# A change to a kernel

A Trainium2 kernel in raw Bass. Each change is traced through the code before it is run; then its result is given, and at the end why.

## The inputs

From the reference program:

~~~python
kernel_name = 'mk_adaln_d1_jaxref_r8_9622e4'
~~~

The reference program's inputs, by name, type and shape:

~~~text
L0_attn_input: float32 [8, 512, 128]
L0_attn_qkv: float32 [128, 3, 16, 64]
L0_attn_q_bias: float32 [16, 64]
L0_attn_positional: float32 [32, 16, 64]
L0_attn_out_kernel: float32 [1024, 128]
L0_attn_out_bias: float32 [128]
L0_ffn_Wg: float32 [128, 16]
L0_ffn_bg: float32 [16]
L0_ffn_W1: float32 [16, 128, 512]
L0_ffn_b1: float32 [16, 512]
L0_ffn_W2: float32 [16, 512, 128]
L0_ffn_b2: float32 [16, 128]
L0_c: float32 [8, 128]
L0_wmod: float32 [128, 768]
~~~

## The kernel

This version passes the check below. Parts that the changes do not touch are left out, as marked.

~~~python
from contextlib import ExitStack
import numpy as np
import concourse.bass as bass
from concourse import mybir
F32 = mybir.dt.float32
F32R = mybir.dt.float32r
BF16 = mybir.dt.bfloat16
U32 = mybir.dt.uint32
ALU = mybir.AluOpType
ACT = mybir.ActivationFunctionType
AX = mybir.AxisListType
P = 128
B, S, D = 8, 512, 128
HEADS, HD, FREQS = 16, 64, 32
PAIRS = HEADS // 2
NJ = B * PAIRS
TILES = B * S // P
QT = S // P
E, FF = 16, 512
CAP = B * S // E
NB = FF // P
ST = CAP // P
EPS = 1e-5
C_QKV = (3.0 * D * HD * HEADS) ** -0.25
C_OUT = (HEADS * HD * D) ** -0.25
NEG = -1e30
BIG = 3e38
WP = 2 * P + P
# ... lines 29 to 38 left out
V_FIRST = [(0, 0), (0, 3), (0, 1), (0, 2)]
V_OF = [(0, 0, 3)] + [(0, 1, t) for t in range(4)] + [(1, 0, t) for t in range(3)]
WALL = 3 * P + 2 * FREQS
# ... lines 42 to 44 left out
def program(nc, x_d, xt_d, wall_d, wv_d, cols_d, wo_d, bo_d, wg_d, bg_d, w1_d, w2_d, b2_d, wmod_d,
            consts_d, ktab_d, iota_d, out_d):
    ctx = ExitStack()
    with ctx:
        def sb(name, shape, dt=F32):
            return ctx.enter_context(nc.sbuf_tensor(name, shape, dt))
        def sem(name):
            return ctx.enter_context(nc.semaphore(name))
        x = sb("x", [P, TILES, D])
        modb = sb("modb", [P, B, 3, D])
        whi = sb("whi", [P, PAIRS, WP], F32R)
        wlo = sb("wlo", [P, PAIRS, WP], F32R)
        wvhi = sb("wvhi", [P, HEADS * HD], F32R)
        wvlo = sb("wvlo", [P, HEADS * HD], F32R)
        raw = sb("raw", [P, PAIRS * WALL + HEADS * HD])
        wall = raw[:, 0:PAIRS * WALL].rearrange("p (a w) -> p a w", a=PAIRS)
        wv = raw[:, PAIRS * WALL:]
# ... lines 62 to 64 left out
        consts = sb("consts", [P, 128 + 512 + 512 + 16 + 128 + TILES])
        ident = consts[:, 0:128]
# ... lines 67 to 71 left out
        smallT = sb("smallT", [P, 96])
# ... lines 73 to 76 left out
        silu = sb("silu", [P, 4, B])
        mrow = sb("mrow", [B, 3, D])
        gtmp = sb("gtmp", [P, 2, B])
        modT = sb("modT", [P, 5, B])
        stats = sb("stats", [P, 2, QT, 6])
        mom = sb("mom", [P, 2, QT, 2])
        rstd = sb("rstd", [P, 2, QT])
        vare = sb("vare", [P, 2, QT])
        mhalf = sb("mhalf", [P, QT])
        hn = sb("hn", [P, S])
        vhi = sb("vhi", [P, S], F32R)
        vlo = sb("vlo", [P, S], F32R)
# ... lines 89 to 96 left out
        h2T = sb("h2T", [P, S])
        wgc = sb("wgc", [P, B, 2 * E])
        c0 = sb("c0", [P, B, E])
        bga = sb("bga", [P, B])
        xh = sb("xh", [P, QT, D])
        xn = sb("xn", [P, QT, D])
# ... lines 103 to 110 left out
        ones16 = sb("ones16", [P, P], BF16)
        qx = sb("qx", [P, 2, S])
        qhi = sb("qhi", [P, 2, S - P], F32R)
        qlo = sb("qlo", [P, 2, S - P], F32R)
        kx = sb("kx", [P, 2, P])
        khi = sb("khi", [P, 2, S], F32R)
        klo = sb("klo", [P, 2, S], F32R)
# ... lines 118 to 142 left out
        bank = [ctx.enter_context(nc.psum_tensor(f"bank{i}", [P, 512], F32)) for i in range(8)]
        scb, trb, prb, otb, opb = bank[0:2], bank[2:4], bank[4:6], bank[6], bank[7]
        free = [*trb, *prb, *scb]
        xtb = prb[1]
        half_o = [otb, scb[1]]
        V_INTO = [opb, prb[1], trb[0], trb[1]]
# ... lines 149 to 155 stand in the diff
                 "xlh iota oneh h2h h2l lim nml tok xl0 xl1 xl2 xl3 xl4 thr w0 w1 w2 w3 w4 w5 w6 w7 w1h w1l tx xt xl hm hr ym y yi ysc0 ysc1 ysc2 ysc3").split()
# ... lines 157 to 167 left out
        def waits(eng, *pairs):
            for name, value in pairs:
                wait(eng, name, value)
# ... lines 171 to 173 left out
        def q_cols(a0, a1, h):
            return (slice(None), slice(a0, a1), slice(h * P, h * P + HD))
        def q_raw(a0, a1, h):
            return (slice(None), slice(a0, a1), slice(h * HD, (h + 1) * HD))
        def g_of(tile, a0, a1):
# ... lines 179 to 185 stand in the diff
        def one(tile, b, *rest):
            return tile[(slice(None), bass.ds(b, 1)) + rest]
# ... lines 188 to 192 left out
        def _(sp):
# ... lines 194 to 201 stand in the diff
            sp.dma_start(wv, wv_d).then_inc(s["w_v"], 16)
            sp.dma_start(wall[:, 4:PAIRS, :], wall_d[:, 4:PAIRS, :]).then_inc(s["wall2"], 16)
# ... lines 204 to 211 stand in the diff
                    .then_inc(s[f"w{slot}"], 16)
# ... lines 213 to 218 left out
            def rows_of(e):
                return xbuf.rearrange("(e t p) w -> e p t w", p=P, t=ST)[e]
            def early_rows(e):
                sp.dma_start(slots[:, e, :, 0:D], rows_of(e)[:, :, 0:D]).then_inc(s["xlh"], 16)
            def other_columns(e):
# ... lines 224 to 230 stand in the diff
                    sp.wait_ge(s["mrow"], 16)
                    sp.dma_start(modb[:, :, :, :].rearrange("p b a d -> p (b a d)"),
                                 mod_dram.rearrange("(o b) w -> o (b w)", o=1).to_broadcast([P, B * 3 * D]))\
                        .then_inc(s["modb"], 16)
                    sp.wait_ge(s["zero"], 2)
# ... lines 236 to 247 stand in the diff
                    store(b)
# ... lines 249 to 283 left out
        def _(gp):
            def root(i, n, added=False):
                gp.wait_ge(s["pch"], 1)
                if not added:
                    gp.wait_ge(s[f"rst{i + 1}"], n)
                    gp.tensor_scalar(vare[:, i, :], mom[:, i, :, 1], EPS, None, ALU.add).then_inc(s[f"va{i + 1}"], 1)
                gp.wait_ge(s[f"va{i + 1}"], n)
                gp.tensor_tensor(rstd[:, i, :], vare[:, i, :], mhalf[:, :], ALU.pow).then_inc(s[f"rs{i + 1}"], 1)
# ... lines 292 to 307 stand in the diff
                half = n & 1
                waits(gp, ("pch", 1), ("vhi", n + 1), ("vlo", n + 1))
# ... lines 310 to 314 left out
                gp.tensor_tensor(vlo[:, :], hn[:, :], vhi[:, :], ALU.subtract).then_inc(s["vlo"], 1)
            def biased(b):
                waits(gp, ("xtl", 16 * b), ("bga", 1))
                gp.tensor_scalar(h2T[:, :], h2T[:, :], bga[:, b - 1:b], None, ALU.add).then_inc(s["xtb"], 1)
# ... lines 319 to 346 left out
            def low_q(j, h):
                waits(gp, ("pch", 1), ("qh", 2 * j + h + 1))
                gp.tensor_tensor(qlo[:, h, :], qx[:, h, P:S], qhi[:, h, :], ALU.subtract).then_inc(s["ql"], 1)
            def divide(j, par, h, *others):
                waits(gp, ("pch", 1), ("rc", 2 * j + h + 1), *others)
                for q in range(QT):
                    part = prob[:, par, h, QOFF[q]:QOFF[q] + P * (q + 1)]
                    end = gp.tensor_scalar(part, part, rsum[:, par, 4 * h + q:4 * h + q + 1], 1.0,
                                           ALU.mult, ALU.mult)
                end.then_inc(s["nm"], 1)
# ... lines 357 to 367 stand in the diff
                        if a in (5, 6):
# ... lines 369 to 387 left out
                    if not (last and a == PAIRS - 1):
                        low_q(j + 1, 0)
                    if last and a == PAIRS - 1:
# ... lines 391 to 401 stand in the diff
            modulate_last()
# ... lines 403 to 406 left out
            def expert(e, r):
                waits(gp, ("pch", 1), ("yi", e + 1))
                for t in range(ST):
                    gp.wait_ge(s["y"], ST * e + t + 1)
                    gp.indirect_dma_start(out=out_d.rearrange("b s d -> (b s) d"),
                                          out_offset=bass.IndirectOffsetOnAxis(ap=yidx[:, r, t:t + 1], axis=0),
                                          in_=ye[r][:, t, :], in_offset=None,
                                          bounds_check=B * S - 1, oob_is_err=False).then_inc(s[f"ysc{r}"], 16)
            for e in range(E):
                expert(e, e % 4)
            for r in range(4):
# ... lines 418 to 427 stand in the diff
                act.activation(g_of(whi, a0, a1), g_mm(a0, a1), ACT.Copy).then_inc(s[name], 1)
            def bias_g(a0, a1, after):
# ... lines 430 to 438 stand in the diff
            act.wait_ge(s["small"], 16)
            act.activation(silu[:, 0, :], smallT[:, 8:16], ACT.Exp, scale=-1.0).then_inc(s["e_silu"], 1)
            act.activation(qbias[0:HD, :, :], smallT[0:HD, 80:96].rearrange("p (h a) -> p h a", h=2), ACT.Copy,
                           scale=1.0 / C_QKV).then_inc(s["bias"], 1)
            act.wait_ge(s["wall0"], 16)
            act.activation(whi[:, 0, 0:2 * P].rearrange("p (h c) -> p h c", h=2)[:, :, 0:HD],
# ... lines 445 to 465 stand in the diff
                act.activation(qhi[:, h, :], qx[:, h, P:S], ACT.Copy).then_inc(s["qh"], 1)
            def evac_v(n, source, g, t):
# ... lines 468 to 484 stand in the diff
                if k == 3:
                    high_wq(4, PAIRS, 1)
# ... lines 487 to 536 left out
            def step(j, par, b, a, first, last):
                before, after = not (first and a == 0), not (last and a == PAIRS - 1)
                high_q(j, 1)
                for k in range(8):
# ... lines 541 to 564 left out
                    if k == 6 and a == 4 and not first:
                        gates(b)
                if after:
# ... lines 568 to 573 stand in the diff
            def high_wq(a0, a1, h):
# ... lines 575 to 592 stand in the diff
                act.activation(w1hi[:, r % 2, :, :], w1[:, r, :, :], ACT.Copy).then_inc(s["w1h"], 1)
# ... lines 594 to 623 left out
        def _(pe):
            def w_table(a0, a1):
                for a in range(a0, a1):
                    last = pe.matmul(g_mm(a, a + 1), wall[:, a, 2 * P:3 * P],
                                     wall[:, a, 3 * P:WALL].rearrange("p (h o f) -> p h o f", h=2, o=1)
                                     .to_broadcast([P, 2, 2, FREQS]), start=True, stop=True)
                last.then_inc(s["wg_mm"], 1)
            def b_table(a0, a1):
                for h in range(2):
                    for a in range(a0, a1):
                        for i in range(2):
                            last = pe.matmul(b_mm(a0)[i * FREQS:(i + 1) * FREQS, h, a:a + 1],
                                             wall[:, a, 3 * P + h * FREQS:3 * P + (h + 1) * FREQS],
                                             smallT[:, a:a + 1], start=True, stop=True)
                last.then_inc(s["wg_mm"], 1)
# ... lines 639 to 650 stand in the diff
                for i, m in enumerate(sections):
                    last = pe.matmul(out[:, i * B:(i + 1) * B], wmod[:, m, :], silu[:, 3, :], start=True, stop=True)
# ... lines 653 to 670 stand in the diff
                else:
                    hi, lo = (t[:, bass.ds(n & 1, 1), :].rearrange("p a s -> p (a s)") for t in (hhi, hlo))
                for i, (w, h) in enumerate(((whi, hi), (whi, lo), (wlo, hi))):
# ... lines 674 to 682 stand in the diff
                        pe.wait_ge(s["hld"], 2 * (n + 1))
                else:
                    wait(pe, "ve", ve)
                project(prb[h][:, :], a, slice(h * P, (h + 1) * P), n, "qp")
# ... lines 687 to 692 stand in the diff
                    last = pe.matmul(out[:, :], h[:, rows], w[:, cols], start=(i == 0), stop=(i == 2))
# ... lines 694 to 701 stand in the diff
                out = scb[k % 2][:, 0:P * (q + 1)]
# ... lines 703 to 783 left out
            def turn(b, first, last):
# ... lines 785 to 802 stand in the diff
                if first and m in range(1, 5):
# ... lines 804 to 817 stand in the diff
                        project_q(j + 1, n, m, 0)
                    if before and k in TURN:
                        transposes(j - 1, 1 - par, *divmod(TURN.index(k), 3))
                    if before and k == 1 and not (last and V_OF[a][0]):
# ... lines 822 to 830 stand in the diff
                        project_out(j - 2, (a - 2) % PAIRS)
                    if (a, k) == (2, 4) and not last:
                        pe.wait_ge(s["ve"], j + 4)
# ... lines 834 to 843 left out
                        first_step(k)
# ... lines 845 to 851 stand in the diff
                    if a == 2 and not last:
                        pe.wait_ge(s["hn"], b + 2)
                    if a in (1, 3, 4, 5) and not first:
                        pe.wait_ge(s[("x2", None, "le", "lge", "prx")[a - 1]], b)
# ... lines 856 to 874 stand in the diff
                              start=True, stop=True)
# ... lines 876 to 984 left out
# ... lines 985 to 997 stand in the diff
                for q in range(QT):
                    end = dve.bn_aggr(mom[:, i, q, :], stats[:, i, q, :])
                end.then_inc(s[f"rst{i + 1}"], 1)
            def add_eps(i, n):
                dve.wait_ge(s[f"rst{i + 1}"], n)
                dve.tensor_scalar(vare[:, i, :], mom[:, i, :, 1], EPS, None, ALU.add).then_inc(s[f"va{i + 1}"], 1)
            def x_of(n, q):
                return x[:, bass.ds(n * QT + q, 1), :].rearrange("p a d -> p (a d)")
            def stats1(n, tiles=range(QT)):
                for q in tiles:
                    end = stats_of(0, q, x_of(n, q))
                if q == QT - 1:
                    end.then_inc(s["st1"], 1)
                    dve.wait_ge(s["st1"], n + 1)
            def xhat1(n, tiles=range(QT)):
                dve.wait_ge(s["rs1"], n + 1)
                for q in tiles:
                    end = dve.tensor_scalar(xn[:, q, :], x_of(n, q), mom[:, 0, q, 0:1], rstd[:, 0, q:q + 1],
                                            ALU.subtract, ALU.mult)
                if q == QT - 1:
                    end.then_inc(s["xn"], 1)
# ... lines 1019 to 1028 stand in the diff
                                  ALU.subtract).then_inc(s["wlo"], 1)
            def low_g(a0, a1, source, after, name):
# ... lines 1031 to 1058 stand in the diff
                waits(dve, ("consts", 16), ("sc", 8 * j + k + 1), ("ex", 8 * j + k - 3))
                dve.tensor_tensor_reduce(out=srow[:, k % 4, 0:w], in0=scb[k % 2][:, 0:w], in1=mask[:, S - w:S],
                                         scale=-1.0, scalar=BIG, op0=ALU.add, op1=ALU.min,
# ... lines 1062 to 1066 left out
            def recip(j, par, h):
                dve.wait_ge(s["ex"], 8 * j + 4 * h + 4)
                dve.reciprocal(rsum[:, par, 4 * h:4 * h + 4], sums[:, par, 4 * h:4 * h + 4]).then_inc(s["rc"], 1)
            def evac_q(j, a, h):
                dve.wait_ge(s["qp"], 2 * j + h + 1)
# ... lines 1072 to 1079 stand in the diff
                dve.scalar_tensor_tensor(olo[:, :], otb[:, :], C_QKV * C_OUT, ohi[:, :], ALU.mult, ALU.subtract)\
# ... lines 1081 to 1186 left out
            def rows_low():
                dve.wait_ge(s["h2h"], 2)
                dve.tensor_tensor(h2lo, row[:, :, 0:D], h2hi, ALU.subtract).then_inc(s["h2l"], 1)
# ... lines 1190 to 1196 stand in the diff
                        dve.tensor_tensor(spread(scaled[:, half * B * E:(half + 1) * B * E]),
# ... lines 1198 to 1207 left out
                dve.tensor_scalar(bga[:, :], modT[:, 4, :], bo[:, 0:1], None, ALU.mult).then_inc(s["bga"], 1)
            def modulation(i):
                if i == 0:
                    dve.wait_ge(s["mev"], 1)
                    dve.tensor_copy(upper16[:, :], upper).then_inc(s["zero"], 1)
# ... lines 1213 to 1219 left out
                else:
                    link(dve.tensor_scalar(size, size, 0.25, None, ALU.max))
# ... lines 1222 to 1236 stand in the diff
                if (a, k) == (1, 3):
# ... lines 1238 to 1262 left out
            def step(j, par, b, a, first, last):
                before, after = not (first and a == 0), not (last and a == PAIRS - 1)
                for k in range(8):
# ... lines 1266 to 1272 left out
                    if k == KLO:
# ... lines 1274 to 1285 stand in the diff
                            evac_q(j + 1, (a + 1) % PAIRS, 0)
# ... lines 1287 to 1299 left out
            def low_wo():
# ... lines 1301 to 1324 stand in the diff
                dve.wait_ge(s["w1h"], e + 1)
# ... lines 1326 to 1329 left out
            def divide_last():
                dve.wait_ge(s["rc"], 2 * NJ)
                for q in range(QT):
                    part = prob[:, 1, 1, QOFF[q]:QOFF[q] + P * (q + 1)]
                    end = dve.tensor_scalar(part, part, rsum[:, 1, 4 + q:5 + q], None, ALU.mult)
# ... lines 1335 to 1409 left out
    consts = np.concatenate([np.eye(P), causal, qtab, desc, upper, token], axis=1)
# ... lines 1411 to 1418 left out
    wall = np.concatenate([q, k, q.transpose(2, 1, 0), post.reshape(P, PAIRS, 2 * FREQS)], axis=2)
    qb = i["L0_attn_q_bias"].reshape(PAIRS, 2, HD)
    heads = np.zeros((P, 2, PAIRS), np.float32)
# ... lines 1422 to 1436 left out
    consts, ktab, iota = host_constants()
# ... lines 1438 to 1446 left out
~~~

## The check

Each version is built for the chip and then run in the instruction-level simulator with its race detector on. The run must end, and the outputs must be finite and agree with the reference within bounds. A version can fail by a data race, a semaphore race, a deadlock, NaN or inf, wrong values, a read of memory that it has not written, or a refusal by the build. The simulator fills memory that was never written with NaN and refuses most reads of bytes that still belong to an earlier tile.

## Change 1, to the kernel above

~~~diff
--- before.py
+++ after.py
@@ -149,7 +149,7 @@
         xbuf = nc.dram_tensor("xbuf", [E * CAP, RW], F32).ap()
         mod_dram = nc.dram_tensor("mod_rows", [B, 3 * D], F32).ap()
         names = ("ident consts open small wall0 wall1 wall2 w_v ktab kxt wlq x0 x1 wmod wmodb misc b2 wo zero "
-                 "e_silu silu wg_mm bias xtl xtb bga scr csum wgc fhi flo whi wlo wlo_k mod_mm modT mev mrow modb gates "
+                 "e_silu silu wg_mm bias klt klp flp x0b xr st0 rst0 va0 rs0 xn0 t_x0 hn0 vh0 ql0 kx0 whp modR xtl xtb bga scr csum wgc fhi flo whi wlo wlo_k mod_mm modT mev mrow modb gates "
                  "st1 st2 rst1 rs1 xn t_x hn vhi vlo hld wv qh ql kl kt wos ol x2t t_a t_s nmr "
                  "sc tt ex rc nm tr evA evB pv oe qp qe kp ke vp ve op "
                  "dch pch va1 va2 x2 rst2 rs2 xh h2a h2 lt le lg lge lm lex oh gate gg pre prx idx scat filled x2st "
@@ -179,7 +179,7 @@
             return tile[:, a0:a1, 0:2 * P].rearrange("p a (h c) -> p a h c", h=2)[:, :, :, HD:P]
         def g_mm(a0, a1):
             i = a0 // 4
-            into = scb[1] if a0 == 0 else trb[i]
+            into = (scb[1] if a0 == 0 else trb[0], opb)[i]
             return into[:, (a0 - 4 * i) * P:(a1 - 4 * i) * P].rearrange("p (a h w) -> p a h w", h=2, w=HD)
         def b_mm(a0):
             return (prb[1] if a0 == 0 else otb)[HD:P, 480:496].rearrange("p (h a) -> p h a", h=2)
@@ -194,8 +194,8 @@
             sp.dma_start(x[:, 0:2, :], x_d[:, 0:2, :]).then_inc(s["x0"], 16)
             sp.dma_start(smallT[:, :], cols_d).then_inc(s["small"], 16)
             sp.dma_start(ident, consts_d[:, 0:128]).then_inc(s["ident"], 16)
+            sp.dma_start(consts[:, 512:], consts_d[:, 128:]).then_inc(s["consts"], 16)
             sp.dma_start(h2T[HD:P, :], ktab_d).then_inc(s["ktab"], 16)
-            sp.dma_start(consts[:, 512:], consts_d[:, 128:]).then_inc(s["consts"], 16)
             for h in range(2):
                 sp.dma_start(kx[HD:P, h, :], ktab_d[:, 0:P]).then_inc(s["kxt"], 16)
             sp.dma_start(wall[:, 1:4, :], wall_d[:, 1:4, :]).then_inc(s["wall1"], 16)
@@ -204,8 +204,9 @@
             sp.dma_start(bo[:, :], bo_d.rearrange("(p a) -> p a", a=1)).then_inc(s["misc"], 16)
             sp.dma_start(wg[:, :], wg_d).then_inc(s["misc"], 16)
             sp.dma_start(bg[:, :], bg_d.rearrange("(a n) -> a n", a=1).to_broadcast([P, E])).then_inc(s["misc"], 16)
-            sp.dma_start(x[:, QT:TILES, :], x_d[:, QT:TILES, :]).then_inc(s["x1"], 16)
+            sp.dma_start(x[:, QT:2 * QT, :], x_d[:, QT:2 * QT, :]).then_inc(s["x1"], 16)
             sp.dma_start(wo[:, :, :], wo_d).then_inc(s["wo"], 16)
+            sp.dma_start(x[:, 2 * QT:TILES, :], x_d[:, 2 * QT:TILES, :]).then_inc(s["xr"], 16)
             out_v = out_d.rearrange("b (t p) d -> p b t d", p=P)
             def load_w1(e, slot):
                 sp.dma_start(w1[:, slot, :, :], w1_d[e].rearrange("p (n d) -> p n d", n=NB))\
@@ -224,7 +225,8 @@
                 sp.dma_start(slots[:, e, :, D:RW], rows_of(e)[:, :, D:RW]).then_inc(s[f"xl{e}"], 16)
             def turn(b, first, last):
                 if first:
-                    sp.wait_ge(s["kt"], 4)
+                    sp.wait_ge(s["klt"], 1)
+                    sp.wait_ge(s["klp"], 1)
                     xt_of(0)
                     sp.wait_ge(s["gates"], 2)
                     sp.dma_start(mod_dram, mrow[:, :, :].rearrange("p a d -> p (a d)")).then_inc(s["mrow"], 16)
@@ -236,12 +238,14 @@
                     for q in range(4):
                         sp.dma_start(xbuf.rearrange("(p r) w -> p r w", p=P)[:, 8 * q:8 * q + 8, :],
                                      fill[:, None, :].to_broadcast([P, 8, RW])).then_inc(s["filled"], 16)
-                    sp.wait_ge(s["flo"], 3)
+                    sp.wait_ge(s["flo"], 1)
+                    sp.wait_ge(s["flp"], 2)
                     sp.wait_ge(s["wlo_k"], 2)
                     sp.wait_ge(s["wlo"], 4)
                     sp.wait_ge(s["wlq"], 2)
                     sp.wait_ge(s["wv"], 2)
-                    sp.wait_ge(s["wg_mm"], 5)
+                    sp.wait_ge(s["wg_mm"], 6)
+                    sp.wait_ge(s["vp"], 5)
                     for e in range(8):
                         load_w1(e, e)
                 else:
@@ -292,16 +296,32 @@
             gp.memset(mhalf[:, :], -0.5).then_inc(s["pch"], 1)
             gp.wait_ge(s["pch"], 1)
             gp.memset(consts[:, 128:512], 0.0).then_inc(s["open"], 1)
-            root(0, 1, True)
+            gp.wait_ge(s["va0"], 1)
+            gp.tensor_tensor(rstd[:, 0, 2:QT], vare[:, 0, 2:QT], mhalf[:, 2:QT], ALU.pow).then_inc(s["rs0"], 1)
+            gp.wait_ge(s["va1"], 1)
+            gp.tensor_tensor(rstd[:, 0, 0:2], vare[:, 0, 0:2], mhalf[:, 0:2], ALU.pow).then_inc(s["rs1"], 1)
+            heads = lambda t: t[:, 0, 0:2 * P].rearrange("p (h c) -> p h c", h=2)[:, :, 0:HD]
+            gp.wait_ge(s["fhi"], 1)
+            gp.tensor_tensor(heads(wlo), wall[:, 0, 0:P].rearrange("p (h d) -> p h d", h=2), heads(whi),
+                             ALU.subtract).then_inc(s["flp"], 1)
+            gp.wait_ge(s["fhi"], 2)
+            gp.tensor_tensor(wlo[:, 0, 2 * P:3 * P], wall[:, 0, P:2 * P], whi[:, 0, 2 * P:3 * P], ALU.subtract)\
+                .then_inc(s["flp"], 1)
+            def high_w(a0, a1):
+                for h in range(2):
+                    gp.tensor_copy(whi[q_cols(a0, a1, h)], wall[q_raw(a0, a1, h)]).then_inc(s["whp"], 1)
+                gp.tensor_copy(whi[:, a0:a1, 2 * P:3 * P], wall[:, a0:a1, P:2 * P]).then_inc(s["whp"], 1)
             def low_wq(a0, a1, h, after):
-                gp.wait_ge(s["whi"], after)
+                gp.wait_ge(s["whp"], after)
                 gp.tensor_tensor(wlo[q_cols(a0, a1, h)], wall[q_raw(a0, a1, h)], whi[q_cols(a0, a1, h)],
                                  ALU.subtract).then_inc(s["wlq"], 1)
-            def low_wv():
+            def split_wv():
+                gp.wait_ge(s["w_v"], 16)
+                gp.tensor_copy(wvhi[:, :], wv).then_inc(s["wv"], 1)
                 gp.wait_ge(s["wv"], 1)
                 gp.tensor_tensor(wvlo[:, :], wv, wvhi[:, :], ALU.subtract).then_inc(s["wv"], 1)
-            def low_wk(a0, a1, after):
-                gp.wait_ge(s["whi"], after)
+            def low_wk(a0, a1, name, after):
+                gp.wait_ge(s[name], after)
                 gp.tensor_tensor(wlo[:, a0:a1, 2 * P:3 * P], wall[:, a0:a1, P:2 * P], whi[:, a0:a1, 2 * P:3 * P],
                                  ALU.subtract).then_inc(s["wlo_k"], 1)
             def copy(n, i):
@@ -357,11 +377,14 @@
             def turn(b, first, last):
                 for a in range(PAIRS):
                     j = 8 * b + a
-                    low_q(j, 1)
+                    if j > 0:
+                        low_q(j, 1)
+                    if first and a == 1:
+                        split_wv()
                     if first and a in (1, 2):
                         copy(0, a - 1)
                     if first and a == 3:
-                        low_wk(4, PAIRS, 8)
+                        low_wk(4, PAIRS, "whi", 5)
                     if not last:
                         if a == 1:
                             root(0, b + 2)
@@ -391,11 +414,17 @@
                         gp.wait_ge(s["scat"], 64 * b)
                     else:
                         divide(j, a % 2, 1, *([("scat", 64 * b)] if a == 7 and not first else []))
+            waits(gp, ("kt", 2), ("flp", 2))
+            gp.tensor_tensor(klo[HD:P, 1, :], h2T[HD:P, :], khi[HD:P, 1, :], ALU.subtract).then_inc(s["klp"], 1)
+            waits(gp, ("klp", 1), ("qh", 1))
+            gp.tensor_tensor(qlo[:, 0, 0:2 * P], qx[:, 0, P:3 * P], qhi[:, 0, 0:2 * P], ALU.subtract)\
+                .then_inc(s["ql"], 1)
+            gp.wait_ge(s["wall1"], 16)
+            high_w(1, 4)
+            low_q(0, 1)
             low_wq(1, 4, 0, 1)
             low_wq(1, 4, 1, 2)
-            low_q(0, 0)
-            low_wk(1, 4, 3)
-            low_wv()
+            low_wk(1, 4, "whp", 3)
             batches(turn)
             gp.drain()
             root(1, B, True)
@@ -418,10 +447,10 @@
                 gp.wait_ge(s[f"ysc{r}"], 16 * ST * E // 4)
         @block.scalar
         def _(act):
-            act.dma_start(x[:, 2:QT, :], x_d[:, 2:QT, :]).then_inc(s["x0"], 16)
-            act.dma_start(wall[:, 0:1, :], wall_d[:, 0:1, :]).then_inc(s["wall0"], 16)
+            act.dma_start(x[:, 2:QT, :], x_d[:, 2:QT, :]).then_inc(s["x0b"], 16)
             wmod_v = wmod_d.rearrange("p (a b) -> p a b", a=6)
             act.dma_start(wmod[:, 0:2, :], wmod_v[:, 0:2, :]).then_inc(s["wmod"], 16)
+            act.dma_start(wall[:, 0:1, :], wall_d[:, 0:1, :]).then_inc(s["wall0"], 16)
             act.dma_start(wmod[:, 2:6, :], wmod_v[:, 2:6, :]).then_inc(s["wmodb"], 16)
             def high_g(a0, a1, after, name):
                 act.wait_ge(s["wg_mm"], after)
@@ -430,9 +459,6 @@
                 act.wait_ge(s["wg_mm"], after)
                 act.activation(qbias[HD:P, :, a0:a1],
                                b_mm(a0)[:, :, a0:a1], ACT.Copy, scale=1.0 / C_QKV).then_inc(s["bias"], 1)
-            def high_wv():
-                act.wait_ge(s["w_v"], 16)
-                act.activation(wvhi[:, :], wv, ACT.Copy).then_inc(s["wv"], 1)
             def high_wo():
                 act.wait_ge(s["wo"], 16)
                 act.activation(wohi[:, :, :], wo, ACT.Copy).then_inc(s["wos"], 1)
@@ -445,21 +471,33 @@
                            wall[:, 0, 0:P].rearrange("p (h d) -> p h d", h=2), ACT.Copy).then_inc(s["fhi"], 1)
             act.activation(whi[:, 0, 2 * P:3 * P], wall[:, 0, P:2 * P], ACT.Copy).then_inc(s["fhi"], 1)
             high_g(0, 1, 1, "fhi")
-            bias_g(0, 1, 2)
-            def normed(n, source=xtb):
+            act.wait_ge(s["mod_mm"], 1)
+            act.activation(modT[:, 0, :], bank[0][:, 0:B], ACT.Copy).then_inc(s["modT"], 1)
+            act.activation(modT[:, 1, :], bank[0][:, B:2 * B], ACT.Copy, bias=1.0).then_inc(s["modT"], 1)
+            def first_high():
+                act.wait_ge(s["t_x0"], 1)
+                act.wait_ge(s["modT"], 2)
+                act.activation(vhi[:, 2 * P:S], opb[:, 2 * P:S], ACT.Identity, bias=modT[:, 0, 0:1],
+                               scale=modT[:, 1, 0:1]).then_inc(s["vh0"], 1)
+                act.wait_ge(s["hn0"], 1)
+                act.activation(vhi[:, 0:2 * P], prb[0][:, 0:2 * P], ACT.Identity, bias=modT[:, 0, 0:1],
+                               scale=modT[:, 1, 0:1]).then_inc(s["vhi"], 1)
+            def normed(n):
                 act.wait_ge(s["t_x"], n + 1)
                 wait(act, "vlo", n)
-                act.activation(hn[:, :], source[:, :], ACT.Identity, bias=modT[:, 0, bass.ds(n, 1)],
+                if n == 1:
+                    act.wait_ge(s["vp"], 5)
+                act.activation(hn[:, :], xtb[:, :], ACT.Identity, bias=modT[:, 0, bass.ds(n, 1)],
                                scale=modT[:, 1, bass.ds(n, 1)]).then_inc(s["hn"], 1)
             def high(n):
                 act.wait_ge(s["hn"], n + 1)
                 wait(act, "vp", 8 * n)
                 wait(act, "hld", 2 * n)
                 act.activation(vhi[:, :], hn[:, :], ACT.Copy).then_inc(s["vhi"], 1)
-            def evac_k(j, h):
+            def evac_k(j, h, source=prb[0]):
                 act.wait_ge(s["kp"], j + 1)
-                act.activation(khi[0:HD, h, :], prb[0][h * HD:(h + 1) * HD, :], ACT.Copy, scale=C_QKV)
-                act.activation(kx[0:HD, h, :], prb[0][h * HD:(h + 1) * HD, 0:P], ACT.Copy, scale=C_QKV)\
+                act.activation(khi[0:HD, h, :], source[h * HD:(h + 1) * HD, :], ACT.Copy, scale=C_QKV)
+                act.activation(kx[0:HD, h, :], source[h * HD:(h + 1) * HD, 0:P], ACT.Copy, scale=C_QKV)\
                     .then_inc(s["ke"], 1)
             def high_q(j, h):
                 act.wait_ge(s["qe"], 2 * j + h + 1)
@@ -468,17 +506,21 @@
                 act.wait_ge(s["vp"], n)
                 act.activation(v[:, g, t, :], source[:, :], ACT.Copy).then_inc(s["ve"], 1)
             def first_step(k):
+                if k == 1:
+                    high_g(1, 4, 3, "whi")
                 if k == 2:
-                    bias_g(1, PAIRS, 4)
-                if k == 3:
-                    high_g(4, PAIRS, 5, "whi")
-                if k == 4:
-                    act.wait_ge(s["wall2"], 16)
+                    bias_g(1, 4, 4)
                 if k >= 4:
                     evac_v(k - 3, V_INTO[k - 4], *V_FIRST[k - 4])
             def second_step(k):
                 if k == 1:
                     high_wo()
+                if k == 3:
+                    high_g(4, PAIRS, 5, "whi")
+                if k == 4:
+                    bias_g(4, PAIRS, 6)
+                if k == 5:
+                    act.wait_ge(s["wall2"], 16)
             def third_step(k):
                 if k == 2:
                     high_wq(4, PAIRS, 0)
@@ -568,6 +610,8 @@
                     evac_k(j + 1, 1)
                 if before:
                     evac_o(j - 1)
+            first_high()
+            bias_g(0, 1, 2)
             act.wait_ge(s["ktab"], 16)
             for h in range(2):
                 act.activation(khi[HD:P, h, :], h2T[HD:P, :], ACT.Copy).then_inc(s["kt"], 1)
@@ -575,18 +619,12 @@
                 act.activation(whi[q_cols(a0, a1, h)], wall[q_raw(a0, a1, h)], ACT.Copy).then_inc(s["whi"], 1)
             def high_wk(a0, a1):
                 act.activation(whi[:, a0:a1, 2 * P:3 * P], wall[:, a0:a1, P:2 * P], ACT.Copy).then_inc(s["whi"], 1)
-            act.wait_ge(s["modT"], 2)
-            normed(0, opb)
-            high(0)
-            act.wait_ge(s["wall1"], 16)
-            high_wq(1, 4, 0)
-            high_wq(1, 4, 1)
-            high_wk(1, 4)
-            high_wv()
+            act.wait_ge(s["kp"], 1)
+            act.wait_ge(s["kxt"], 32)
+            act.activation(khi[0:HD, 0, :], opb[0:HD, :], ACT.Copy, scale=C_QKV).then_inc(s["ke"], 1)
             high_q(0, 0)
-            evac_k(0, 0)
-            evac_k(0, 1)
-            high_g(1, 4, 3, "whi")
+            act.activation(kx[0:HD, 0, :], opb[0:HD, 0:P], ACT.Copy, scale=C_QKV).then_inc(s["kx0"], 1)
+            evac_k(0, 1, opb)
             batches(turn)
             def high_w1(r, landed):
                 act.wait_ge(s[f"w{r}"], landed)
@@ -639,12 +677,14 @@
             def idle(n, into=prb[0]):
                 for _ in range(n):
                     pe.matmul(into[:, 0:P], ones16[:, :], ones16[:, :], start=True, stop=True)
-            pe.wait_ge(s["zero"], 2)
-            idle(36)
+            def idle_wide(n):
+                for _ in range(n):
+                    pe.matmul(prb[0][:, :].rearrange("p (t c) -> p t c", t=QT), ones16[:, :],
+                              ones16[:, None, :].to_broadcast([P, QT, P]), start=True, stop=True)
+            pe.wait_ge(s["zero"], 1)
+            idle_wide(10)
             pe.wait_ge(s["wall0"], 16)
             w_table(0, 1)
-            pe.wait_ge(s["small"], 16)
-            b_table(0, 1)
             pe.wait_ge(s["silu"], 1)
             pe.wait_ge(s["wmod"], 16)
             def mod_table(out, *sections):
@@ -653,18 +693,47 @@
                 last.then_inc(s["mod_mm"], 1)
             mod_table(bank[0], 0, 1)
             pe.wait_ge(s["ident"], 16)
-            idle(20)
-            def turn_x(n, out=xtb):
+            def turn_x(n):
                 pe.wait_ge(s["xn"], n + 1)
                 for q in range(QT):
-                    last = pe.transpose(out[:, q * P:(q + 1) * P], xn[:, q, :], ident)
+                    last = pe.transpose(xtb[:, q * P:(q + 1) * P], xn[:, q, :], ident)
                 last.then_inc(s["t_x"], 1)
-            turn_x(0, opb)
+            pe.wait_ge(s["xn0"], 1)
+            for q in (2, 3):
+                last = pe.transpose(opb[:, q * P:(q + 1) * P], xn[:, q, :], ident)
+            last.then_inc(s["t_x0"], 1)
+            pe.wait_ge(s["xn"], 1)
+            for q in (0, 1):
+                last = pe.transpose(prb[0][:, q * P:(q + 1) * P], xn[:, q, :], ident)
+            last.then_inc(s["t_x"], 1)
+            pe.wait_ge(s["small"], 16)
+            b_table(0, 1)
+            idle(4, trb[0])
+            def first_products():
+                k_of = lambda w, x_, i: pe.matmul(opb[:, :], w[:, 0, 2 * P:3 * P], x_, start=(i == 0), stop=(i == 2))
+                q_of = lambda h, w, x_, i: pe.matmul(prb[h][:, :], w[:, 0, h * P:(h + 1) * P], x_,
+                                                     start=(i == 0), stop=(i == 2))
+                pe.wait_ge(s["fhi"], 3)
+                pe.wait_ge(s["flp"], 2)
+                pe.wait_ge(s["flo"], 1)
+                pe.wait_ge(s["hn"], 1)
+                pe.wait_ge(s["vhi"], 1)
+                k_of(whi, vhi[:, :], 0)
+                k_of(wlo, vhi[:, :], 1)
+                q_of(0, whi, vhi[:, :], 0)
+                pe.wait_ge(s["vlo"], 1)
+                k_of(whi, vlo[:, :], 2).then_inc(s["kp"], 1)
+                q_of(0, wlo, vhi[:, :], 1)
+                q_of(0, whi, vlo[:, :], 2).then_inc(s["qp"], 1)
+                pe.wait_ge(s["bias"], 2)
+                q_of(1, whi, vhi[:, :], 0)
+                q_of(1, wlo, vhi[:, :], 1)
+                q_of(1, whi, vlo[:, :], 2).then_inc(s["qp"], 1)
+            first_products()
             pe.wait_ge(s["wmodb"], 16)
             mod_table(trb[1], 3, 4, 2)
             pe.matmul(otb[0:B, 0:3 * D], silu[:, 3, :], wmod[:, 3:6, :].rearrange("p a d -> p (a d)"),
                       start=True, stop=True).then_inc(s["mod_mm"], 1)
-            idle(8)
             def project(out, a, cols, n, name):
                 if n is None:
                     hi, lo = vhi[:, :], vlo[:, :]
@@ -674,9 +743,7 @@
                     last = pe.matmul(out, w[:, a, cols], h, start=(i == 0), stop=(i == 2))
                 last.then_inc(s[name], 1)
             def project_q(j, n, a, h, ve=0):
-                if n is None and j == 0:
-                    pe.wait_ge(s["vlo"], 1)
-                elif h == 0:
+                if h == 0:
                     if j > 1:
                         pe.wait_ge(s["kl"], 2 * j)
                     if n is not None and (a == 0 or j == 5):
@@ -687,6 +754,9 @@
             def project_k(j, n, a):
                 pe.wait_ge(s["qe"], 2 * j + 1)
                 project(prb[0][:, :], a, slice(2 * P, 3 * P), n, "kp")
+            def plain_v(out, g, t):
+                pe.matmul(out[:, :], hn[:, t * P:(t + 1) * P], wv[:, g * S:(g + 1) * S], start=True, stop=True)\
+                    .then_inc(s["vp"], 1)
             def project_v(out, g, t):
                 cols, rows = slice(g * S, (g + 1) * S), slice(t * P, (t + 1) * P)
                 for i, (h, w) in enumerate(((vhi, wvhi), (vhi, wvlo), (vlo, wvhi))):
@@ -694,8 +764,15 @@
                 last.then_inc(s["vp"], 1)
             def scores(j, k):
                 h, q = k // QT, ORDER[k % QT]
+                if j == 0 and k == 0:
+                    pe.wait_ge(s["ql0"], 1)
+                elif k % QT == 0 or (j == 0 and k == 1):
+                    pe.wait_ge(s["ql"], 2 * j + h + 1)
+                if j == 0 and k == 3:
+                    pe.wait_ge(s["kx0"], 1)
+                if j == 0 and k == 4:
+                    pe.wait_ge(s["klp"], 1)
                 if k % QT == 0:
-                    pe.wait_ge(s["ql"], 2 * j + h + 1)
                     if k == 0 or j in (0, NJ - 1):
                         pe.wait_ge(s["kl"], 2 * j + h + 1)
                 wait(pe, "tt", 8 * j + k - 1)
@@ -785,18 +862,27 @@
                 for a in range(PAIRS):
                     step(8 * b + a, a % 2, b, a, first, last)
             def first_step(k):
-                if k == 2:
-                    pe.wait_ge(s["modT"], 3)
-                    w_table(4, PAIRS)
+                if k == 0:
+                    pe.wait_ge(s["wall1"], 16)
+                    w_table(1, 4)
+                if k == 1:
+                    b_table(1, 4)
                 if k == 4:
-                    pe.wait_ge(s["wv"], 2)
+                    pe.wait_ge(s["w_v"], 16)
                 if k == 5:
                     pe.wait_ge(s["qe"], 2)
                 if k == 7:
-                    pe.wait_ge(s["whi"], 5)
-                    pe.wait_ge(s["wlo"], 2)
+                    pe.wait_ge(s["modR"], 1)
                 if k >= 4:
-                    project_v(V_INTO[k - 4], *V_FIRST[k - 4])
+                    plain_v(V_INTO[k - 4], *V_FIRST[k - 4])
+            def second_step(k):
+                if k == 1:
+                    pe.wait_ge(s["wall2"], 16)
+                    pe.wait_ge(s["ve"], 1)
+                    w_table(4, PAIRS)
+                if k == 2:
+                    pe.wait_ge(s["bias"], 3)
+                    b_table(4, PAIRS)
             def step(j, par, b, a, first, last):
                 before, after = not (first and a == 0), not (last and a == PAIRS - 1)
                 n, m = (b, a + 1) if a + 1 < PAIRS else (b + 1, 0)
@@ -804,14 +890,14 @@
                     n = None
                 for k in range(8):
                     if k == 4 and a == 3 and first:
-                        pe.wait_ge(s["whi"], 8)
+                        pe.wait_ge(s["whi"], 5)
                         pe.wait_ge(s["wlo"], 4)
                         pe.wait_ge(s["wlo_k"], 2)
                     if k == 4 and before and after:
                         project_q(j + 1, n, m, 0)
                     scores(j, k)
                     if k == 4 and a == 0 and first:
-                        pe.wait_ge(s["whi"], 4)
+                        pe.wait_ge(s["whi"], 1)
                         pe.wait_ge(s["wlo"], 1)
                         pe.wait_ge(s["wlq"], 2)
                         pe.wait_ge(s["wlo_k"], 1)
@@ -822,9 +908,17 @@
                         pe.wait_ge(s["qe"], 2 * j + 2)
                         if a == 5:
                             pe.wait_ge(s["vlo"], b + 2)
-                        project_v(prb[1], *V_OF[a][1:])
+                        if first and a == 2:
+                            pe.wait_ge(s["wv"], 2)
+                        if first and a == 1:
+                            plain_v(prb[1], *V_OF[a][1:])
+                        else:
+                            project_v(prb[1], *V_OF[a][1:])
+                    if first and a == 1:
+                        second_step(k)
                     if first and (a, k) == (2, 2):
                         pe.wait_ge(s["wos"], 2)
+                        pe.wait_ge(s["wlo"], 2)
                     if k == 2 and not (first and a < 2):
                         if a == 2 and not first:
                             pe.wait_ge(s["x2t"], b)
@@ -845,7 +939,7 @@
                     if first and (a, k) == (1, 7):
                         pe.wait_ge(s["misc"], 48)
                         pe.wait_ge(s["mev"], 1)
-                        pe.wait_ge(s["bias"], 3)
+                        pe.wait_ge(s["bias"], 4)
                     if k == 7 and before:
                         weighted(j - 1, (a - 1) % PAIRS, 8 * b + 4 * ((a - 1) // 4) + 4)
                 if after:
@@ -856,19 +950,8 @@
                     if first and a == 5:
                         pe.wait_ge(s["wgc"], 2)
                     project_q(j + 1, n, m, 1, 8 * B if last and V_OF[a][0] else j + 4 if before else 2)
-            pe.wait_ge(s["fhi"], 3)
-            pe.wait_ge(s["flo"], 3)
-            project_q(0, None, 0, 0)
-            project_q(0, None, 0, 1)
-            project_k(0, None, 0)
-            pe.wait_ge(s["wall1"], 16)
-            w_table(1, 4)
-            pe.wait_ge(s["wall2"], 16)
-            b_table(1, PAIRS)
-            pe.wait_ge(s["hn"], 1)
-            idle(6, opb)
             pe.wait_ge(s["kxt"], 32)
-            pe.wait_ge(s["kt"], 4)
+            pe.wait_ge(s["klt"], 1)
             def fill_in(n):
                 for _ in range(n):
                     pe.matmul(prb[0][:, :], wohi[:, 0, :], wohi[:, 0:4, :].rearrange("p a d -> p (a d)"),
@@ -985,13 +1068,9 @@
         @block.vector
         def _(dve):
             link = Chain(dve, s["dch"])
+            dve.memset(ones16[:, :], 1.0).then_inc(s["zero"], 1)
             link(dve.memset(fill[:, :], 0.0))
             dve.memset(fill[:, RW - 1:RW], float(NOWHERE)).then_inc(s["zero"], 1)
-            dve.memset(ones16[:, :], 1.0).then_inc(s["zero"], 1)
-            dve.wait_ge(s["e_silu"], 1)
-            link(dve.tensor_scalar(silu[:, 1, :], silu[:, 0, :], 1.0, None, ALU.add))
-            link(dve.reciprocal(silu[:, 2, :], silu[:, 1, :]))
-            dve.tensor_tensor(silu[:, 3, :], silu[:, 2, :], smallT[:, 8:16], ALU.mult).then_inc(s["silu"], 1)
             def stats_of(i, q, source):
                 return dve.bn_stats(stats[:, i, q, :], source)
             def aggregate(i, n):
@@ -1019,10 +1098,30 @@
             def low(n):
                 dve.wait_ge(s["vhi"], n + 1)
                 dve.tensor_tensor(vlo[:, :], hn[:, :], vhi[:, :], ALU.subtract).then_inc(s["vlo"], 1)
-            dve.wait_ge(s["x0"], 32)
-            stats1(0)
-            aggregate(0, 1)
-            add_eps(0, 1)
+            def first_stats(q0, landed, done, moments, ready):
+                dve.wait_ge(s[landed], 16)
+                for q in (q0, q0 + 1):
+                    end = stats_of(0, q, x_of(0, q))
+                end.then_inc(s[done], 1)
+                dve.wait_ge(s[done], 1)
+                for q in (q0, q0 + 1):
+                    end = dve.bn_aggr(mom[:, 0, q, :], stats[:, 0, q, :])
+                end.then_inc(s[moments], 1)
+                dve.wait_ge(s[moments], 1)
+                dve.tensor_scalar(vare[:, 0, q0:q0 + 2], mom[:, 0, q0:q0 + 2, 1], EPS, None, ALU.add)\
+                    .then_inc(s[ready], 1)
+            def first_xhat(q0, ready, done):
+                dve.wait_ge(s[ready], 1)
+                for q in (q0, q0 + 1):
+                    end = dve.tensor_scalar(xn[:, q, :], x_of(0, q), mom[:, 0, q, 0:1], rstd[:, 0, q:q + 1],
+                                            ALU.subtract, ALU.mult)
+                end.then_inc(s[done], 1)
+            first_stats(2, "x0b", "st0", "rst0", "va0")
+            first_stats(0, "x0", "st1", "rst1", "va1")
+            dve.wait_ge(s["e_silu"], 1)
+            link(dve.tensor_scalar(silu[:, 1, :], silu[:, 0, :], 1.0, None, ALU.add))
+            link(dve.reciprocal(silu[:, 2, :], silu[:, 1, :]))
+            dve.tensor_tensor(silu[:, 3, :], silu[:, 2, :], smallT[:, 8:16], ALU.mult).then_inc(s["silu"], 1)
             def low_wq(a0, a1, h, after):
                 dve.wait_ge(s["whi"], after)
                 dve.tensor_tensor(wlo[q_cols(a0, a1, h)], wall[q_raw(a0, a1, h)], whi[q_cols(a0, a1, h)],
@@ -1031,28 +1130,25 @@
                 dve.wait_ge(s[source], after)
                 dve.tensor_tensor(g_of(wlo, a0, a1), g_mm(a0, a1), g_of(whi, a0, a1), ALU.subtract)\
                     .then_inc(s[name], 1)
-            dve.wait_ge(s["fhi"], 1)
-            heads = lambda t: t[:, 0, 0:2 * P].rearrange("p (h c) -> p h c", h=2)[:, :, 0:HD]
-            dve.tensor_tensor(heads(wlo), wall[:, 0, 0:P].rearrange("p (h d) -> p h d", h=2), heads(whi),
-                              ALU.subtract).then_inc(s["flo"], 1)
-            dve.wait_ge(s["fhi"], 2)
-            dve.tensor_tensor(wlo[:, 0, 2 * P:3 * P], wall[:, 0, P:2 * P], whi[:, 0, 2 * P:3 * P], ALU.subtract)\
-                .then_inc(s["flo"], 1)
-            xhat1(0)
-            dve.wait_ge(s["mod_mm"], 1)
-            dve.tensor_copy(modT[:, 0, :], bank[0][:, 0:B]).then_inc(s["modT"], 1)
-            dve.tensor_scalar(modT[:, 1, :], bank[0][:, B:2 * B], 1.0, None, ALU.add).then_inc(s["modT"], 1)
+            first_xhat(2, "rs0", "xn0")
+            first_xhat(0, "rs1", "xn")
             low_g(0, 1, "fhi", 3, "flo")
-            def low_table():
-                dve.wait_ge(s["kt"], 2)
-                dve.tensor_tensor(klo[HD:P, :, :], h2T[HD:P, None, :].to_broadcast([HD, 2, S]), khi[HD:P, :, :],
-                                  ALU.subtract).then_inc(s["kt"], 2)
-            low_table()
+            dve.wait_ge(s["modT"], 2)
+            dve.wait_ge(s["t_x"], 1)
+            dve.tensor_scalar(hn[:, 0:2 * P], prb[0][:, 0:2 * P], modT[:, 1, 0:1], modT[:, 0, 0:1], ALU.mult, ALU.add)\
+                .then_inc(s["hn0"], 1)
+            dve.wait_ge(s["vh0"], 1)
+            dve.tensor_scalar(hn[:, 2 * P:S], opb[:, 2 * P:S], modT[:, 1, 0:1], modT[:, 0, 0:1], ALU.mult, ALU.add)\
+                .then_inc(s["hn"], 1)
+            dve.wait_ge(s["hn"], 1)
             low(0)
-            dve.wait_ge(s["mod_mm"], 2)
-            link(dve.tensor_copy(modT[:, 2, :], trb[1][:, 0:B]))
-            link(dve.tensor_scalar(modT[:, 3, :], trb[1][:, B:2 * B], 1.0, None, ALU.add))
-            dve.tensor_copy(modT[:, 4, :], trb[1][:, 2 * B:3 * B]).then_inc(s["modT"], 1)
+            dve.wait_ge(s["kt"], 1)
+            dve.tensor_tensor(klo[HD:P, 0, :], h2T[HD:P, :], khi[HD:P, 0, :], ALU.subtract).then_inc(s["klt"], 1)
+            def late_columns():
+                dve.wait_ge(s["mod_mm"], 2)
+                dve.tensor_copy(modT[:, 2, :], trb[1][:, 0:B])
+                dve.tensor_scalar(modT[:, 3, :], trb[1][:, B:2 * B], 1.0, None, ALU.add)
+                dve.tensor_copy(modT[:, 4, :], trb[1][:, 2 * B:3 * B]).then_inc(s["modR"], 1)
             def scores(j, par, k):
                 q = ORDER[k % QT]
                 w = P * (q + 1)
@@ -1072,8 +1168,9 @@
                 dve.scalar_tensor_tensor(qx[:, h, :], prb[h][:, :], qbias[:, h, a:a + 1], qtab,
                                          ALU.add, ALU.mult).then_inc(s["qe"], 1)
             def low_k(j, h):
+                source = opb if j == 0 else prb[0]
                 dve.wait_ge(s["ke"], 2 * j + h + 1)
-                dve.scalar_tensor_tensor(klo[0:HD, h, :], prb[0][h * HD:(h + 1) * HD, :], C_QKV, khi[0:HD, h, :],
+                dve.scalar_tensor_tensor(klo[0:HD, h, :], source[h * HD:(h + 1) * HD, :], C_QKV, khi[0:HD, h, :],
                                          ALU.mult, ALU.subtract).then_inc(s["kl"], 1)
             def low_o(j):
                 dve.wait_ge(s["oe"], j + 1)
@@ -1190,7 +1287,7 @@
             def gate_weights(i):
                 spread = lambda t: t.rearrange("p (b e) -> p b e", e=E)
                 if i == 0:
-                    dve.wait_ge(s["modT"], 3)
+                    dve.wait_ge(s["modR"], 1)
                     dve.memset(ones32, 1.0).then_inc(s["scr"], 1)
                     dve.memset(wgc[:, :, E:2 * E], 0.0).then_inc(s["scr"], 1)
                     for half, m in ((0, 3), (1, 2)):
@@ -1222,15 +1319,21 @@
                     dve.scalar_tensor_tensor(g_, sign, -1.0, size, ALU.add, ALU.mult).then_inc(s["gates"], 1)
             def before_attention(n, a, k):
                 if n == 1:
-                    if (a, k) == (1, 0):
+                    if (a, k) == (0, 6):
                         dve.wait_ge(s["x1"], 16)
-                        stats1(1)
+                    if (a, k) in ((0, 6), (0, 7)):
+                        stats1(1, range(2 * k - 12, 2 * k - 10))
+                    if (a, k) == (0, 7):
                         aggregate(0, 2)
-                else:
-                    if (a, k) in ((0, 2), (0, 3)):
-                        stats1(n, range(2 * k - 4, 2 * k - 2))
-                    if (a, k) == (0, 5):
-                        aggregate(0, n + 1)
+                    if (a, k) in ((2, 0), (2, 1)):
+                        xhat1(1, range(2 * k, 2 * k + 2))
+                    return
+                if n == 2 and (a, k) == (0, 2):
+                    dve.wait_ge(s["xr"], 16)
+                if (a, k) in ((0, 2), (0, 3)):
+                    stats1(n, range(2 * k - 4, 2 * k - 2))
+                if (a, k) == (0, 5):
+                    aggregate(0, n + 1)
                 if (a, k) in ((1, 5), (1, 6)):
                     xhat1(n, range(2 * k - 10, 2 * k - 8))
             def after_attention(b, a, k):
@@ -1274,12 +1377,15 @@
                         low_k(j, 1)
                     if not before:
                         first_step(k)
-                    if first and (a, k) == (1, 1):
-                        rows_of()
                     if first and (a, k) == (1, 3):
                         low_wo()
+                    if first and (a, k) == (1, 5):
+                        low_g(4, PAIRS, "whi", 2, "wlo")
+                    if first and (a, k) == (1, 7):
+                        dve.wait_ge(s["misc"], 48)
+                        dve.wait_ge(s["bias"], 4)
                     if first and (a, k) in ((3, 0), (3, 1)):
-                        low_wq(4, PAIRS, k, k + 6)
+                        low_wq(4, PAIRS, k, k + 3)
                     if k == 4:
                         recip(j, par, 0)
                         if after and not before:
@@ -1301,24 +1407,29 @@
                 dve.wait_ge(s["wos"], 1)
                 dve.tensor_tensor(wolo[:, :, :], wo, wohi[:, :, :], ALU.subtract).then_inc(s["wos"], 1)
             def first_step(k):
+                if k == 0:
+                    late_columns()
+                if k == 1:
+                    low_g(1, 4, "whi", 1, "wlo")
                 if k == 4:
                     dve.wait_ge(s["bias"], 3)
+                if k == 5:
+                    rows_of()
                 if k == 6:
                     dve.tensor_scalar(base[:, :], desc, -float(CAP), float(E * CAP), ALU.mult, ALU.add)\
                         .then_inc(s["zero"], 1)
-                if k == 5:
-                    low_g(4, PAIRS, "whi", 5, "wlo")
             def rows_of():
-                dve.wait_ge(s["misc"], 48)
                 dve.wait_ge(s["mod_mm"], 3)
                 dve.tensor_copy(mrow[:, :, :].rearrange("p a d -> p (a d)"), otb[0:B, 0:3 * D]).then_inc(s["mev"], 1)
             dve.wait_ge(s["consts"], 16)
             dve.wait_ge(s["open"], 1)
             dve.wait_ge(s["bias"], 2)
             evac_q(0, 0, 0)
+            low_k(0, 0)
+            dve.wait_ge(s["qh"], 1)
+            dve.tensor_tensor(qlo[:, 0, 2 * P:S - P], qx[:, 0, 3 * P:S], qhi[:, 0, 2 * P:S - P], ALU.subtract)\
+                .then_inc(s["ql0"], 1)
             evac_q(0, 0, 1)
-            low_k(0, 0)
-            low_g(1, 4, "whi", 4, "wlo")
             batches(turn)
             def low_w1(e, par):
                 slot = e % 8
~~~

### Trace

1. Hunks in order.
- Names: new semaphores klt, klp, flp, x0b, xr, st0, rst0, va0, rs0, xn0, t_x0, hn0, vh0, ql0, kx0, whp, modR.
- `g_mm`: a0=0 in scb[1], a0=1 in trb[0] columns 128:512, a0=4 in opb.
- sp: consts before ktab; x split into x1 and xr; new waits klt, klp, flo 1, flp 2, wg_mm 6, vp 5.
- gp: split roots, pair-0 wlo (flp), `high_w` (whp), `split_wv`, klo head 1 (klp), part of qlo head 0.
- act: x0b, modT 0/1 from bank[0], `first_high` writes vhi from opb and prb[0], reordered `high_g`/`bias_g`, `evac_k` from opb for j=0.
- pe: `idle_wide`, split transposes, `first_products`, `plain_v`, `first_step`/`second_step`, new whi counts.
- dve: split statistics, hn halves, klt, `late_columns`, moved `low_g`, `rows_of`, part of qlo.

Banks: scb = 0,1; trb = 2,3; prb = 4,5; otb = 6; opb = 7.

2. Counts. wg_mm: w(0,1)=1, b(0,1)=2, w(1,4)=3, b(1,4)=4, w(4,8)=5, b(4,8)=6; act waits 1, 2, 3, 4, 5, 6 in matching calls. whi: `high_g(1,4)`=1, `high_g(4,8)`=2, two `high_wq`=3,4, `high_wk`=5; dve waits 1, 2, k+3 = 3,4, pe and gp wait 5. bias: 1 early, then 2, 3, 4. wlo: 1, 2, then 3, 4. All agree. ql: gp's partial gives 1, `low_q(0,1)` gives 2, and turn skips it for j=0, so later values are unchanged.

3. First tile, banks 4 and 7. Do act and dve meet in one bank? The Trainium skill, PSUM — Partial Sum Buffer, says two engines on one bank and quadrant collide, reads included. act reads opb after t_x0 and raises vh0; dve reads opb only after `wait_ge(s["vh0"], 1)`. dve reads prb[0] and raises hn0; act reads it after `wait_ge(s["hn0"], 1)`. pe's `k_of` and `q_of(0)` overwrite both after `hn` 1 and `vhi` 1. Each pair is ordered. The idle matmuls into prb[0] precede the transposes on the same engine, where matmuls complete in order.

4. Bank 1. w(0,1) is read by act (fhi 3), then by dve `low_g` (flo 1); pe waits flo 1 before any scores. Bank 0: act's modT reads precede vhi, which pe awaits. Bank 5: `bias_g(0,1,2)` reads b_mm(0), and `q_of(1)` sits behind `wait_ge(s["bias"], 2)`. Closed.

5. opb holding K for j=0. act writes khi head 0 (ke 1), then `high_q(0,0)`, then the kx copy reading opb (kx0), then `evac_k(0, 1, opb)` (ke 2). dve runs `evac_q(0,0,0)`, then `low_k(0, 0)`, whose only wait is `ke` ≥ 1.
- `low_k(0,0)` reads `opb[0:64, :]` as soon as ke = 1.
- act's `activation(kx[0:HD, 0, :], opb[0:HD, 0:P])` reads the same partitions 0–63 of bank 7.
- What does act wait on in between? `high_q(0,0)` waits `qe` ≥ 1, raised by `evac_q(0,0,0)`, the instruction before `low_k(0,0)` on dve. Nothing from `low_k` (kl) is awaited.
- What does dve wait on? Not kx0; only pe waits kx0, at k=3.
- Both reads are released by the same point: dve starts `low_k` right after `evac_q`, act does one copy of 384 columns and then reads opb. A 512-column PSUM read on dve and act's qhi copy take comparable time, so overlap is possible.

In the old `evac_k` the increment stood on the kx copy, after both reads of partitions 0–63, so `low_k(j,0)` followed them; `evac_k(j,1)` works on partitions 64–127, other quadrants. The change moves the increment ahead of the kx copy. Result: a ScalarE read and a VectorE read on bank 7, quadrants 0 and 1, with no ordering. It is read against read, so whether the detector counts it as a bank conflict decides; the change's own hn0/vh0 waits of step 3 guard exactly this pattern.

6. Bank 3 (trb[1]). `mod_table(trb[1], 3, 4, 2)` is read by `late_columns`; `plain_v` into V_INTO[3] waits modR 1. That increment sits on the last of three unlinked dve reads, with disjoint outputs in modT. Readers of modT 2–4 wait modR in `gate_weights`. Other writers of trb[1] (transposes) start at j=1, later on pe. Closed by modR.

7. Bank 2. `idle(4, trb[0])` then w(1,4) at k=0, all pe. act reads (whi 1), dve reads after whi 1 (wlo 1). `plain_v` into trb[0] at k=6 follows pe's `wlo` 1 wait at k=4. Deadlock? dve k=1 waits whi 1, act's `first_step(1)` waits wg_mm 3, issued by pe at k=0; the position of act's call in its loop is left out, but pe reaches k=0's table after waits only on ql0, kl 1, ql-free items. No cycle.

8. opb reused at k=4 for V. Earlier readers: act's `evac_k(0,1)` and dve `low_k(0,1)`. pe's scores(0,4) waits kl ≥ 2 since j=0, and `low_k(0,1)` follows ke 2. Ordered. Then w(4,8) into opb waits ve 1. The out projection at (2,2) waits wlo 2. b(4,8) into otb[64:128, 480:496] waits bias 3; `rows_of` reads otb[0:8] at dve k=5, other quadrant. b(1,4) at pe k=1 likewise. `weighted` at (1,7) waits mev 1 and bias 4.

9. hn and wv. `plain_v` reads hn five times (vp 1–5); `normed(1)` waits vp 5, sp waits vp 5 before loading w1. hn is complete: pe awaited hn 1, and the first half has hn0 then vhi. fp32 operands with 512 columns fit one bank. vhi computed by act and hn by dve may differ in rounding; vlo = hn − vhi absorbs that.

10. gp. `low_q(0,1)` waits qh 2; act's `high_q(0,1)` waits qe 2, dve gives it before its batches. `low_wq` waits whp 1, 2 and `low_wk` 3, all same-engine with semaphores. rstd halves have rs0 and rs1; root(0, 2) at a=1 waits rst1 2 and rewrites vare and rstd, long after xn through dve's order. scores(0,0) with ql0 only: ORDER is left out; the qhi and qx parts follow qh 1 through dve. `h2T` reload waits klt and klp, which cover both kt copies.

11. Moved waits. `evac_q` for pair 4 needs bias 4, awaited at (1,7). `misc` 48 moves to (1,7) on dve; its users are left out. kxt is now awaited by act before kx, harmless. smallT read by dve is covered through e_silu. `zero` ≥ 1 on pe is met first by the ones16 memset; later increments come from the same engine, in order.

12. Weighing. Counts agree, no cycle appears and no read of unwritten bytes was found. The one open place is step 5: act's kx copy and dve's `low_k(0,0)` read bank 7, partitions 0–63, with no semaphore between them on any schedule. It comes early, before the first scores. The forecast is a PSUM bank conflict reported as a data race; a pass remains possible if read-against-read is not counted.

Verdict before the run: it fails with a data race (chance of passing: 36 in 100).

### Result

The version failed with a data race.

~~~text
PsumBankConflict: PSUM bank conflict (core 0): Activation READ(bank7) and the earlier DVE READ(bank7) both use PSUM bank 7, partitions 0-31, and nothing orders them: the earlier instruction is DVE instruction #27 and engine Activation is only synchronized with DVE instructions through #26.
Prior Instruction I-11582 : DVE TensorScalarPtr wait:S[s_ke]>=1 out=[dt.float32r@klo_set:[[1024, 64], [1, 512]]] in=[dt.float32@bank7_set:[[512, 64], [1, 512]], 0.03993394401539203, dt.float32r@khi_set:[[1024, 64], [1, 512]]] op0=AluOpType.mult reverse0=False op1=AluOpType.subtract reverse1=False apply_transpose=False is_tensor_scalar_addr=False is_scalar_tensor_tensor=True is_tensor_tensor_scan=False negate_second_output=False  update:S[s_kl]++1
Current Instruction I-2011 : ACT Activation out=[dt.float32@kx_set:[[256, 64], [1, 128]]] in=[dt.float32@bank7_set:[[512, 64], [1, 128]], 0, 0.03993394401539203, 0] func=ActivationFunctionType.Copy  update:S[s_kx0]++1
~~~

## Trying a fix

Step 5 of the trace found this fault: the prior instruction is `low_k(0, 0)` on DVE (#27, `s_ke` ≥ 1, raises `s_kl`), the current one the Activation copy into `kx` (`s_kx0`), both reading bank 7, partitions 0-63. ScalarE must wait for `kl` 1, which keeps `low_k` early.

~~~diff
--- before.py
+++ after.py
@@ -624,4 +624,5 @@
             act.activation(khi[0:HD, 0, :], opb[0:HD, :], ACT.Copy, scale=C_QKV).then_inc(s["ke"], 1)
             high_q(0, 0)
+            act.wait_ge(s["kl"], 1)
             act.activation(kx[0:HD, 0, :], opb[0:HD, 0:P], ACT.Copy, scale=C_QKV).then_inc(s["kx0"], 1)
             evac_k(0, 1, opb)
~~~

With `kl` at 1, `low_k(0, 0)` has finished reading `opb` before ScalarE reads it. That instruction needs only `ke` 1 and `evac_q`, both ahead of the new wait, so no cycle arises; `kl` 2 needs `ke` 2, raised after the wait. `evac_k(0, 1, opb)` uses partitions 64-127 and meets `low_k(0, 1)` through `ke` 2. The remaining risk is a second fault behind this early one, in the reordered first steps or the left-out lines. Chance of passing: 69 in 100.

The patched version passed the check.

The pass confirms that ordering the two bank 7 reads was enough in the simulator; the patched version was not run on a chip. The patch cures the fault. It gives up the overlap of these reads, and ScalarE's later `evac_k(0, 1, opb)` now also follows `low_k(0, 0)`. A wait of DVE for `kx0` before `low_k(0, 0)` is another place. DVE's waits for `consts` 16, `open` 1, `bias` 2 and `qp` 1 stand ahead of the instruction of `evac_q(0, 0, 0)`. They are all met once `high_q(0, 0)` has its `qe` 1, before the new wait.

## Why change 1 failed

The rule comes from the Trainium skill, PSUM — Partial Sum Buffer: two engines on one bank and quadrant collide, reads against reads included. In the passing kernel `evac_k` raised `ke` on the `kx` copy, the second of its two reads, so DVE's read followed both.

On a chip the run would be harmed when the reads overlap: by that page the run ends with status 1004 and colliding readers mostly get wrong data (not run).

The trace in hindsight. The forecast was right, and step 5 decided it. The message settles the doubt of steps 5 and 12: read against read counts.

Step 7 is false in "after waits only on ql0, kl 1, ql-free items". pe also waits `kxt` 32 and `klt` 1 before its batches, and `wall1` 16 in `first_step(0)`.

Step 5's "comparable time" was a guess and was not needed. Step 11 is false in part in "its users are left out": the `bga` line, which reads `bo`, is printed. Steps 7, 10 and 11 rested on left-out lines: act's loop, ORDER, and the call that runs the `bga` line with any other users of `misc`. The patched version leaves those places unchanged and passes in the simulator. The trace named no second fault, and the run showed none.

To carry over. When a change moves a semaphore increment to an earlier one of several reads of a PSUM bank, list the reads left after the increment and check whether the engine it releases touches the same bank and quadrant. Two reads by different engines need ordering too.
